# A change to a kernel

A Trainium2 kernel in raw Bass for eight cores. Each change is traced through the code before it is run; then its result is given, and at the end why.

## The inputs

From the reference program:

~~~python
kernel_name = 'mk_seq_preln_d1_jaxref_2048_fac5c6'
def setup_inputs(seed: int = 0):
    np.random.seed(seed)
    _w = jnp.asarray
    def _L0_attn_setup():
        import jax, jax.numpy as jnp
        import numpy as np
        B, S, E, H, G = (2, 2048, 2048, 16, 4)
        D = E // H
        key = jax.random.key(seed)
        ks = jax.random.split(key, 7)
        scale = 1.0 / np.sqrt(E)
        x = jax.random.normal(ks[0], (B, S, E), dtype=jnp.float32)
        Wq = jax.random.normal(ks[1], (H, E, D), dtype=jnp.float32) * scale
        bq = jax.random.normal(ks[2], (H, D), dtype=jnp.float32) * 0.02
        Wk = jax.random.normal(ks[3], (G, E, D), dtype=jnp.float32) * scale
        bk = jax.random.normal(ks[4], (G, D), dtype=jnp.float32) * 0.02
        Wv = jax.random.normal(ks[5], (G, E, D), dtype=jnp.float32) * scale
        bv = jax.random.normal(ks[6], (G, D), dtype=jnp.float32) * 0.02
        return {'x': x, 'Wq': Wq, 'bq': bq, 'Wk': Wk, 'bk': bk, 'Wv': Wv, 'bv': bv}
    _L0_attn_in = _L0_attn_setup()
    def _L0_ffn_setup():
        import jax, jax.numpy as jnp
        import numpy as np
        EPS = 1e-08
        def rms_norm(x, eps=EPS):
            mean = jnp.mean(x, axis=-1, keepdims=True)
            var = jnp.var(x, axis=-1, keepdims=True)
            return (x - mean) / jnp.sqrt(var + eps)
        def activation_quant(x):
            s = 127.0 / jnp.max(jnp.abs(x), axis=-1, keepdims=True)
            return jnp.clip(jnp.round(s * x), -128, 127) / s
        def ternary_matmul(x, w):
            return jnp.matmul(x, jnp.sign(w).T)
        key = jax.random.key(seed)
        k0, k1, k2, k3 = jax.random.split(key, 4)
        B, S, D, H = (4, 2048, 2048, 8192)
        x = jax.random.normal(k0, (B, S, D), dtype=jnp.float32)
        W_g = jax.random.normal(k1, (H, D), dtype=jnp.float32) * 0.01
        W_u = jax.random.normal(k2, (H, D), dtype=jnp.float32) * 0.01
        W_d = jax.random.normal(k3, (D, H), dtype=jnp.float32) * 0.01
        return {'x': x, 'W_g': W_g, 'W_u': W_u, 'W_d': W_d}
    _L0_ffn_in = _L0_ffn_setup()
    _d = {
        "L0_attn_x": _L0_attn_in["x"],
        "L0_attn_Wq": _L0_attn_in["Wq"],
        "L0_attn_bq": _L0_attn_in["bq"],
        "L0_attn_Wk": _L0_attn_in["Wk"],
        "L0_attn_bk": _L0_attn_in["bk"],
        "L0_attn_Wv": _L0_attn_in["Wv"],
        "L0_attn_bv": _L0_attn_in["bv"],
        "L0_ffn_W_g": _L0_ffn_in["W_g"],
        "L0_ffn_W_u": _L0_ffn_in["W_u"],
        "L0_ffn_W_d": _L0_ffn_in["W_d"],
    }
    _x0 = _d["L0_attn_x"]
    _d["L0_attn_x"] = jax.random.normal(jax.random.fold_in(jax.random.key(seed), 1), (4, 4096, 2048), dtype=_x0.dtype)
    del _x0
    return _d
~~~

## The kernel

This version passes the check below.

~~~python
import numpy as np
import ml_dtypes
import concourse.bass as bass
import concourse.mybir as mybir
from concourse.bass_utils import run_bass_kernel_spmd
F32 = mybir.dt.float32
BF16 = mybir.dt.bfloat16
AX = mybir.AxisListType.X
AF = mybir.ActivationFunctionType
ALU = mybir.AluOpType
BF16NP = ml_dtypes.bfloat16
MAGIC = float(1.5 * 2 ** 23)
EXPC = 16.0
RSQ = float(1.0 / np.sqrt(128.0))
EPS1 = 1e-5
EPS2 = 1e-8
NT = 32
NO = 16
EC = 16
H = 16
G = 4
E = 2048
HT = 64
FH = 8192
NGRP = 2
GT = NO // NGRP
TOK = GT * 128
NQ = 4
DTILE = HT // 4
PERGRP = 2 * HT + NQ * DTILE
NW = NGRP * PERGRP
NSTG = 3
NSG = 4
NETB = 6
def build_program():
    nc = bass.Bass("TRN2", target_bir_lowering=False, dynamic_dma_scratch_size=8192)
    SEM = nc.alloc_semaphore
    d_x = nc.dram_tensor("x_tiles", [NT, 128, E], F32, kind="ExternalInput").ap()
    d_wq = nc.dram_tensor("wq_in", [EC, 128, H * 128], F32, kind="ExternalInput").ap()
    d_wkv = nc.dram_tensor("wkv_in", [EC, 128, 2 * G * 128], F32, kind="ExternalInput").ap()
    d_bq = nc.dram_tensor("bqT", [128, H], F32, kind="ExternalInput").ap()
    d_bk = nc.dram_tensor("bkT", [128, G], F32, kind="ExternalInput").ap()
    d_bv = nc.dram_tensor("bv_bcast", [128, G * 128], F32, kind="ExternalInput").ap()
    d_wg = nc.dram_tensor("w_g", [HT, 128, E], F32, kind="ExternalInput").ap()
    d_wu = nc.dram_tensor("w_u", [HT, 128, E], F32, kind="ExternalInput").ap()
    d_wd = nc.dram_tensor("w_d", [NQ * DTILE, 128, E], F32, kind="ExternalInput").ap()
    d_mask = nc.dram_tensor("mask_tab", [128, 1024], BF16, kind="ExternalInput").ap()
    d_identb = nc.dram_tensor("identb", [128, 128], BF16, kind="ExternalInput").ap()
    d_cst = nc.dram_tensor("cst", [128, 8], F32, kind="ExternalInput").ap()
    d_xln = nc.dram_tensor("xln_scr", [NO, 128, E], BF16).ap()
    d_x1 = nc.dram_tensor("x1_scr", [NO, 128, E], F32).ap()
    d_xq = nc.dram_tensor("xq_scr", [NO, 128, E], BF16).ap()
    d_out = nc.dram_tensor("out", [NO, 128, E], F32, kind="ExternalOutput").ap()
    S0 = (nc.sbuf_base + 31) // 32 * 32
    at = [S0]
    def const(name, shape, dt, size):
        t = nc.alloc_sbuf_tensor_at(name, shape, dt, offset=at[0])
        at[0] += (size + 31) // 32 * 32
        return t
    identb = const("identb_sb", [128, 128], BF16, 256)
    bqT = const("bqT_sb", [128, H], F32, 64)
    bkT = const("bkT_sb", [128, G], F32, 16)
    cst = const("cst_sb", [128, 8], F32, 32)
    stats = const("stats", [128, 24], F32, 96)
    st = const("st", [128, 32], F32, 128)
    qstats = const("qstats", [128, 24], F32, 96)
    qs = const("qs", [128, 16], F32, 64)
    rden = const("rden", [128, 4], F32, 16)
    W = S0 + 1536
    K = W + 65536
    V = K + 32768
    P = V + NT * G * 129 * 2
    assert at[0] <= W and P + 88064 <= nc.sbuf_usable_end
    def SB(name, cols, dt, off):
        return nc.alloc_sbuf_tensor_at(name, [128, cols], dt, offset=off)
    Wq = SB("Wq", EC * H * 128, BF16, W)
    Kt = [SB(f"Kt{g}", NT * 128, BF16, K + 8192 * g) for g in range(G)]
    Vt = SB("Vt", NT * G * 129, BF16, V)
    Wkv = SB("Wkv", EC * 1024, BF16, P)
    xst = [SB(f"xst{i}", E, F32, P + 32768 + 8192 * i) for i in range(3)]
    xtm = [SB(f"xln_tm{i}", E, BF16, P + 57344 + 4096 * i) for i in range(2)]
    xfm = [SB(f"xln_fm{i}", 2 * E, BF16, P + 65536 + 8192 * i) for i in range(2)]
    bvb = SB("bvb", G * 128, F32, P + 81920)
    msk = SB("msk", 1024, BF16, P + 83968)
    Q = [SB(f"Q{i}", H * 128, BF16, P + 4096 * i) for i in range(2)]
    etb = [SB(f"etb{i}", 1024, BF16, P + 8192 + 2048 * i) for i in range(NETB)]
    zt = SB("zt", E, F32, P + 20480)
    xqt = SB("xq_tm", E, BF16, P + 28672)
    xr = [SB(f"xr{i}", E, F32, P + 32768 + 8192 * i) for i in range(2)]
    xqf = [SB(f"xqf{i}", E, BF16, P + 49152 + 4096 * i) for i in range(2)]
    xlo = [SB(f"xlo{i}", E, BF16, P + 57344 + 4096 * i) for i in range(2)]
    xqT = SB("xqT", GT * E, BF16, W)
    stg = [SB(f"stg{i}", E, F32, W + 32768 + 8192 * i) for i in range(NSTG)]
    sg_at = [W + 57344, W + 61440, P + 65536, P + 69632]
    sg = [SB(f"sg{i}", E, BF16, sg_at[i]) for i in range(NSG)]
    pT = SB("pT", HT * TOK, BF16, K)
    gsb = [SB(f"g_sb{i}", TOK, BF16, P + 73728 + 2048 * i) for i in range(2)]
    x1s = [SB(f"x1s{i}", 512, F32, P + 77824 + 2048 * i) for i in range(4)]
    Wkv3 = Wkv[:].rearrange("p (c n) -> p c n", c=EC)
    Wq3 = Wq[:].rearrange("p (c n) -> p c n", c=EC)
    Vt4 = Vt[:].rearrange("p (t g d) -> p t g d", t=NT, g=G)
    xqT3 = xqT[:].rearrange("p (t n) -> p t n", t=GT)
    psum0 = (nc.psum_base, nc.psum_top)
    PS = nc.alloc_psum_tensor
    xtr = [PS(f"xtr{i}", [128, E], BF16) for i in range(2)]
    kvp = [PS(f"kvp{i}", [128, 512], F32) for i in range(4)]
    nc.psum_base, nc.psum_top = psum0
    s2 = [PS(f"s2_{i}", [128, 1024], F32) for i in range(2)]
    o_ps = PS("o_ps", [128, 1024], F32)
    qb = [PS(f"qb{i}", [128, 512], F32) for i in range(2)]
    nc.psum_base, nc.psum_top = psum0
    gps, ups = [], []
    for i in range(2):
        gps.append(PS(f"g_ps{i}", [128, TOK], F32))
        ups.append(PS(f"u_ps{i}", [128, TOK], F32))
    nc.psum_base, nc.psum_top = psum0
    dps = [PS(f"d_ps{i}", [128, 512], F32) for i in range(8)]
    def o_head(h):
        c = 512 * (h // 2) + 129 * (h % 2)
        return o_ps[:, c:c + 128], o_ps[:, c:c + 129]
    den = o_ps[:].rearrange("p (b c) -> p b c", b=2)[:, :, 0:258].rearrange(
        "p b (h d) -> p b h d", d=129)[:, :, :, 128:129]
    units = []
    for j in range(NO):
        for g in range(G):
            for i, kp in enumerate([j] + list(range(j))):
                units.append((j, g, i, kp))
    NU = len(units)
    def u0(j, g):
        return 2 * j * (j + 1) + g * (j + 1)
    fill = [("q", 0, g) for g in range(G)]
    for j in range(NO):
        for g in range(G):
            if g == 2 and j >= 2:
                fill += [("x", j - 2, 0), ("x", j - 2, 1)]
            if j + 1 < NO:
                fill.append(("q", j + 1, g))
    fill += [("x", j, half) for j in (NO - 2, NO - 1) for half in range(2)]
    nth = {f: m for m, f in enumerate(fill)}
    NF = len(fill)
    def atoms(j, i):
        n = j + 1
        return [a for a, where in enumerate((0, 0, n // 3, 2 * n // 3)) if where == i]
    c_in = SEM("consts_loaded")
    ones_ok = SEM("ones_set")
    wkv_in = SEM("wkv_loaded")
    wq_in = SEM("wq_loaded")
    x_in = [SEM(f"xst{i}_loaded") for i in range(3)]
    bn_ok = SEM("bn_stats_done")
    mv_ok = SEM("mean_var_done")
    sd_ok = SEM("std_done")
    rs_ok = SEM("rstd_done")
    nm_ok = SEM("negmr_done")
    norm_ok = SEM("xln_tm_done")
    xtr_ok = SEM("xtr_done")
    fm_ok = SEM("xln_fm_done")
    kvp_ok = SEM("kv_piece_done")
    vev_ok = SEM("v_evicted")
    kev_ok = SEM("k_evicted")
    xln_out = [SEM(f"xln_fm{i}_stored") for i in range(2)]
    xlo_in = [SEM(f"xlo{i}_loaded") for i in range(2)]
    xr_in = [SEM(f"xr{i}_loaded") for i in range(2)]
    fil_ok = SEM("fill_done")
    fev_ok = SEM("fill_evicted")
    s_ok = SEM("scores_done")
    exp_ok = SEM("exp_done")
    mk_ok = SEM("masked")
    pv_ok = SEM("pv_done")
    rd_ok = SEM("rden_done")
    x1_ok = SEM("x1_done")
    x1_out = [SEM(f"xr{i}_stored") for i in range(2)]
    bn2_ok = SEM("bn2_stats_done")
    mv2_ok = SEM("mean_var2_done")
    pool_ok = SEM("pool_step_done")
    z_ok = SEM("z_done")
    am_ok = SEM("absmax_done")
    ram_ok = SEM("absmax_recip_done")
    sc_ok = SEM("quant_scales_done")
    rnd_ok = SEM("z_rounded")
    xqt_ok = SEM("xq_tm_done")
    xq_out = [SEM(f"xqf{i}_stored") for i in range(2)]
    xqT_in = SEM("xqT_loaded")
    w_in = [SEM(f"stg{i}_loaded") for i in range(NSTG)]
    sg_ok = SEM("weights_signed")
    tile_ok = SEM("weight_tile_used")
    si_ok = SEM("silu_done")
    p_ok = SEM("p_done")
    d_ok = SEM("down_bank_done")
    ev_ok = SEM("out_slice_done")
    sl_in = [SEM(f"x1s{i}_loaded") for i in range(4)]
    o_out = [SEM(f"x1s{i}_stored") for i in range(4)]
    def used(n):
        grp, i = n // PERGRP, n % PERGRP
        return (PERGRP - NQ) * grp + i + 1 - max(0, i - 2 * HT + 1) // DTILE
    def w_src(n):
        i = n % PERGRP
        if i < 2 * HT:
            return (d_wg, d_wu)[i % 2][i // 2]
        return d_wd[i - 2 * HT]
    with nc.Block() as block:
        @block.sync
        def _(y):
            for sb_t, src in ((identb, d_identb), (bqT, d_bq), (bkT, d_bk), (cst, d_cst),
                              (bvb, d_bv), (msk, d_mask)):
                y.dma_start(out=sb_t[:], in_=src).then_inc(c_in, 16)
            for t in range(3):
                y.dma_start(out=xst[t][:], in_=d_x[t]).then_inc(x_in[t], 16)
            for t in range(NT):
                if t + 3 < NT:
                    y.wait_ge(norm_ok, t + 1)
                    y.dma_start(out=xst[t % 3][:], in_=d_x[t + 3]).then_inc(x_in[t % 3], 16)
                if t % 2 == 0:
                    j = t // 2
                    y.wait_ge(fm_ok, t + 1)
                    y.dma_start(out=d_xln[j], in_=xfm[j % 2][:, 0:E]).then_inc(xln_out[j % 2], 16)
            def load_xlo(j):
                y.wait_ge(xln_out[j % 2], 16 * (j // 2 + 1))
                y.dma_start(out=xlo[j % 2][:], in_=d_xln[j]).then_inc(xlo_in[j % 2], 16)
            def load_w(n):
                if n >= NSTG:
                    y.wait_ge(sg_ok, n - NSTG + 1)
                y.dma_start(out=stg[n % NSTG][:], in_=w_src(n)).then_inc(w_in[n % NSTG], 16)
            def store_xqf(j):
                y.wait_ge(fev_ok, nth["x", j, 1] + 1)
                y.dma_start(out=d_xq[j], in_=xqf[j % 2][:]).then_inc(xq_out[j % 2], 16)
            def load_xqT(grp):
                y.wait_ge(xq_out[0], 16 * GT // 2 * (grp + 1))
                y.wait_ge(xq_out[1], 16 * GT // 2 * (grp + 1))
                y.dma_start(out=xqT3, in_=d_xq[GT * grp:GT * grp + GT].transpose([1, 0, 2])
                            ).then_inc(xqT_in, 16)
            y.wait_ge(xtr_ok, NT)
            load_xlo(0)
            load_xlo(1)
            y.wait_ge(norm_ok, NT)
            for j in range(2):
                y.dma_start(out=xr[j][:], in_=d_x[2 * j]).then_inc(xr_in[j], 16)
            for j in range(NO):
                if j + 2 < NO:
                    y.wait_ge(fil_ok, nth["q", j, 3] + 1)
                    load_xlo(j + 2)
                if j >= 2:
                    store_xqf(j - 2)
                if j == NO - 1:
                    load_w(3)
                y.wait_ge(x1_ok, G * (j + 1))
                y.dma_start(out=d_x1[j], in_=xr[j % 2][:]).then_inc(x1_out[j % 2], 16)
                if j + 2 < NO:
                    y.wait_ge(x1_out[j % 2], 16 * (j // 2 + 1))
                    y.wait_ge(z_ok, j + 1)
                    y.dma_start(out=xr[j % 2][:], in_=d_x[2 * (j + 2)]).then_inc(xr_in[j % 2], 16)
                if j == NO - 2:
                    y.wait_ge(fil_ok, nth["q", NO - 1, 3] + 1)
                    for n in range(NSTG):
                        load_w(n)
                    load_xqT(0)
            store_xqf(NO - 2)
            for n in range(4, 7):
                load_w(n)
            store_xqf(NO - 1)
            for n in range(7, NW):
                if n == 2 * HT + 8:
                    y.wait_ge(tile_ok, 2 * HT)
                    load_xqT(1)
                load_w(n)
        @block.gpsimd
        def _(gp):
            gp.memset(Vt4[:, :, :, 128:129], 1.0).then_inc(ones_ok, 1)
            for c in range(EC):
                gp.dma_start(out=Wkv3[:, c, :], in_=d_wkv[c]).then_inc(wkv_in, 16)
            for c in range(EC):
                gp.wait_ge(fm_ok, c + 2)
                gp.dma_start(out=Wq3[:, c, :], in_=d_wq[c]).then_inc(wq_in, 16)
            gp.wait_ge(c_in, 16 * 6)
            for j in range(NO):
                k = 7 * j
                gp.wait_ge(mv2_ok, j + 1)
                gp.tensor_tensor(qs[:, 2:3], qs[:, 1:2], cst[:, 1:2], ALU.add).then_inc(pool_ok, 1)
                gp.wait_ge(pool_ok, k + 1)
                gp.tensor_tensor(qs[:, 3:4], qs[:, 2:3], cst[:, 0:1], ALU.pow).then_inc(pool_ok, 1)
                gp.wait_ge(pool_ok, k + 2)
                gp.tensor_tensor(qs[:, 4:5], qs[:, 3:4], qs[:, 3:4], ALU.mult).then_inc(pool_ok, 1)
                gp.wait_ge(pool_ok, k + 3)
                gp.tensor_tensor(qs[:, 5:6], qs[:, 4:5], qs[:, 1:2], ALU.mult).then_inc(pool_ok, 1)
                gp.wait_ge(pool_ok, k + 4)
                gp.tensor_tensor(qs[:, 6:7], qs[:, 5:6], cst[:, 2:3], ALU.add).then_inc(pool_ok, 1)
                gp.wait_ge(pool_ok, k + 5)
                gp.tensor_tensor(qs[:, 7:8], qs[:, 6:7], cst[:, 0:1], ALU.pow).then_inc(pool_ok, 1)
                gp.wait_ge(pool_ok, k + 6)
                gp.tensor_tensor(qs[:, 8:9], qs[:, 3:4], qs[:, 7:8], ALU.mult).then_inc(pool_ok, 1)
            def load_slice(s):
                if s >= 4:
                    gp.wait_ge(o_out[s % 4], 16 * (s // 4))
                grp, q, t = s // 32, s // 8 % 4, s % 8
                gp.dma_start(out=x1s[s % 4][:], in_=d_x1[GT * grp + t][:, 512 * q:512 * q + 512]
                             ).then_inc(sl_in[s % 4], 16)
            def store_slice(s):
                grp, q, t = s // 32, s // 8 % 4, s % 8
                gp.wait_ge(ev_ok, s + 1)
                gp.dma_start(out=d_out[GT * grp + t][:, 512 * q:512 * q + 512], in_=x1s[s % 4][:]
                             ).then_inc(o_out[s % 4], 16)
            gp.wait_ge(x1_out[0], 16 * NO // 2)
            gp.wait_ge(x1_out[1], 16 * NO // 2)
            gp.wait_ge(mk_ok, G * NO)
            NS = NGRP * NQ * 8
            for s in range(4):
                load_slice(s)
            for b in range(0, NS, 4):
                for s in range(b, b + 4):
                    store_slice(s)
                if b + 4 < NS:
                    for s in range(b + 4, b + 8):
                        load_slice(s)
            for i in range(4):
                gp.wait_ge(o_out[i], 16 * NS // 4)
        @block.vector
        def _(v):
            def bn(t):
                v.wait_ge(x_in[t % 3], 16 * (t // 3 + 1))
                for c in range(4):
                    i = v.bn_stats(stats[:, 6 * c:6 * c + 6], xst[t % 3][:, 512 * c:512 * c + 512])
                i.then_inc(bn_ok, 1)
                v.wait_ge(bn_ok, t + 1)
                v.bn_aggr(st[:, 8 * (t % 4):8 * (t % 4) + 2], stats[:]).then_inc(mv_ok, 1)
            def rstd(t):
                b = 8 * (t % 4)
                v.wait_ge(sd_ok, t + 1)
                v.reciprocal(st[:, b + 3:b + 4], st[:, b + 2:b + 3]).then_inc(rs_ok, 1)
                v.wait_ge(rs_ok, t + 1)
                v.tensor_scalar(st[:, b + 4:b + 5], st[:, b:b + 1], st[:, b + 3:b + 4], -1.0,
                                ALU.mult, ALU.mult).then_inc(nm_ok, 1)
            def fm(t):
                v.wait_ge(xtr_ok, t + 1)
                if t >= 4:
                    v.wait_ge(kvp_ok, 6 * (t // 2 - 1))
                    if t % 2 == 0:
                        v.wait_ge(xln_out[t // 2 % 2], 16 * (t // 4))
                v.tensor_copy(xfm[t // 2 % 2][:, E * (t % 2):E * (t % 2) + E], xtr[t % 2][:]
                              ).then_inc(fm_ok, 1)
            def vev(t):
                idx = 6 * (t // 2) + t % 2
                v.wait_ge(kvp_ok, idx + 1)
                v.tensor_tensor(Vt4[:, t, :, 0:128],
                                kvp[idx % 4][:].rearrange("p (g d) -> p g d", g=G),
                                bvb[:].rearrange("p (g d) -> p g d", g=G), ALU.add
                                ).then_inc(vev_ok, 1)
            for j in range(-2, NT // 2):
                for h in range(2):
                    if j >= 0:
                        if j == 0 and h == 0:
                            v.wait_ge(c_in, 16 * 6)
                            v.wait_ge(ones_ok, 1)
                        vev(2 * j + h)
                    if 2 * j + 4 + h < NT:
                        bn(2 * j + 4 + h)
                    if 0 <= 2 * j + 2 + h < NT:
                        fm(2 * j + 2 + h)
                    if 2 * j + 4 + h < NT:
                        rstd(2 * j + 4 + h)
            def q_evict(j, g):
                m = nth["q", j, g]
                v.wait_ge(fil_ok, m + 1)
                v.tensor_tensor(Q[j % 2][:, 512 * g:512 * g + 512].rearrange("p (h q) -> p h q", h=4),
                                qb[m % 2][:].rearrange("p (h q) -> p h q", h=4),
                                bqT[:, 4 * g:4 * g + 4].unsqueeze(2).broadcast_to([128, 4, 128]),
                                ALU.add).then_inc(fev_ok, 1)
            def xq_evict(j):
                for half in range(2):
                    m = nth["x", j, half]
                    v.wait_ge(fil_ok, m + 1)
                    if j >= 2 and half == 0:
                        v.wait_ge(xq_out[j % 2], 16 * (j // 2))
                    v.tensor_copy(xqf[j % 2][:, 1024 * half:1024 * half + 1024],
                                  qb[m % 2][:].bitcast(BF16)).then_inc(fev_ok, 1)
            def mask(j, g):
                v.wait_ge(exp_ok, u0(j, g) + 1)
                e = etb[u0(j, g) % NETB]
                v.tensor_tensor(e[:], e[:], msk[:], ALU.mult).then_inc(mk_ok, 1)
            def x1(j, g):
                v.wait_ge(pv_ok, u0(j, g) + j + 1)
                v.reciprocal(rden[:].rearrange("p (b h d) -> p b h d", b=2, d=1), den).then_inc(rd_ok, 1)
                v.wait_ge(rd_ok, G * j + g + 1)
                if g == 0:
                    v.wait_ge(xr_in[j % 2], 16 * (j // 2 + 1))
                for h in range(4):
                    cs = slice(512 * g + 128 * h, 512 * g + 128 * h + 128)
                    i = v.scalar_tensor_tensor(xr[j % 2][:, cs], o_head(h)[0], rden[:, h:h + 1],
                                               xr[j % 2][:, cs], ALU.mult, ALU.add)
                i.then_inc(x1_ok, 1)
            def quant(j, piece):
                x = xr[j % 2]
                if piece == 0:
                    v.wait_ge(x1_ok, G * (j + 1))
                    for c in range(4):
                        i = v.bn_stats(qstats[:, 6 * c:6 * c + 6], x[:, 512 * c:512 * c + 512])
                    i.then_inc(bn2_ok, 1)
                    v.wait_ge(bn2_ok, j + 1)
                    v.bn_aggr(qs[:, 0:2], qstats[:]).then_inc(mv2_ok, 1)
                elif piece == 1:
                    v.wait_ge(pool_ok, 7 * (j + 1))
                    v.tensor_scalar(zt[:], x[:], qs[:, 0:1], qs[:, 8:9],
                                    ALU.subtract, ALU.mult).then_inc(z_ok, 1)
                elif piece == 2:
                    v.wait_ge(z_ok, j + 1)
                    v.reduce_max(qs[:, 9:10], zt[:], axis=AX,
                                 apply_absolute_value=True).then_inc(am_ok, 1)
                    v.wait_ge(am_ok, j + 1)
                    v.reciprocal(qs[:, 10:11], qs[:, 9:10]).then_inc(ram_ok, 1)
                    v.tensor_scalar(qs[:, 12:13], qs[:, 9:10], float(1.0 / 127.0), None, ALU.mult)
                    v.wait_ge(ram_ok, j + 1)
                    v.tensor_scalar(qs[:, 11:12], qs[:, 10:11], 127.0, None,
                                    ALU.mult).then_inc(sc_ok, 1)
                else:
                    v.wait_ge(sc_ok, j + 1)
                    v.tensor_scalar(zt[:], zt[:], qs[:, 11:12], MAGIC,
                                    ALU.mult, ALU.add).then_inc(rnd_ok, 1)
                    v.wait_ge(rnd_ok, j + 1)
                    if j >= 1:
                        v.wait_ge(fil_ok, nth["x", j - 1, 1] + 1)
                    v.tensor_scalar(xqt[:], zt[:], MAGIC, qs[:, 12:13],
                                    ALU.subtract, ALU.mult).then_inc(xqt_ok, 1)
            for g in range(G):
                q_evict(0, g)
            for j in range(NO):
                for g in range(G):
                    mask(j, g)
                    if j >= 1:
                        quant(j - 1, g)
                    if g == 2 and j >= 2:
                        xq_evict(j - 2)
                    if j + 1 < NO:
                        q_evict(j + 1, g)
                    x1(j, g)
            xq_evict(NO - 2)
            for piece in range(4):
                quant(NO - 1, piece)
            xq_evict(NO - 1)
            for grp in range(NGRP):
                for ht in range(HT):
                    k, n = HT * grp + ht, PERGRP * grp + 2 * ht
                    v.wait_ge(tile_ok, used(n + 1))
                    v.wait_ge(si_ok, k + 1)
                    if k == 32:
                        for i in range(2):
                            v.wait_ge(x1_out[i], 16 * NO // 2)
                            v.wait_ge(xq_out[i], 16 * NO // 2)
                    v.tensor_tensor(pT[:, TOK * ht:TOK * ht + TOK], ups[ht % 2][:], gsb[ht % 2][:],
                                    ALU.mult).then_inc(p_ok, 1)
                for s in range(32 * grp, 32 * grp + 32):
                    v.wait_ge(d_ok, s + 1)
                    v.wait_ge(sl_in[s % 4], 16 * (s // 4 + 1))
                    v.tensor_tensor(x1s[s % 4][:], dps[s % 8][:], x1s[s % 4][:],
                                    ALU.add).then_inc(ev_ok, 1)
        @block.scalar
        def _(s):
            def norm(t):
                b = 8 * (t % 4)
                s.wait_ge(mv_ok, t + 1)
                s.activation(st[:, b + 2:b + 3], st[:, b + 1:b + 2], AF.Sqrt,
                             bias=cst[:, 1:2]).then_inc(sd_ok, 1)
                s.wait_ge(nm_ok, t + 1)
                if t >= 2:
                    s.wait_ge(xtr_ok, t - 1)
                s.activation(xtm[t % 2][:], xst[t % 3][:], AF.Identity, bias=st[:, b + 4:b + 5],
                             scale=st[:, b + 3:b + 4]).then_inc(norm_ok, 1)
            def kev(j, g):
                idx = 6 * j + 2 + g
                s.wait_ge(kvp_ok, idx + 1)
                s.activation(Kt[g][:, 256 * j:256 * j + 256], kvp[idx % 4][:, 0:256], AF.Identity,
                             bias=bkT[:, g:g + 1]).then_inc(kev_ok, 1)
            def sign(n):
                s.wait_ge(w_in[n % NSTG], 16 * (n // NSTG + 1))
                if n >= NSG:
                    grp, i = (n - NSG) // PERGRP, (n - NSG) % PERGRP - 2 * HT
                    if i >= 0 and i % DTILE == DTILE - 1:
                        s.wait_ge(d_ok, 32 * grp + 8 * (i // DTILE + 1))
                    else:
                        s.wait_ge(tile_ok, used(n - NSG))
                s.activation(sg[n % NSG][:], stg[n % NSTG][:], AF.Sign).then_inc(sg_ok, 1)
            s.wait_ge(c_in, 16 * 6)
            for j in range(-2, NT // 2):
                if 2 * j + 4 < NT:
                    norm(2 * j + 4)
                if j >= 0:
                    kev(j, 0)
                if 2 * j + 5 < NT:
                    norm(2 * j + 5)
                if j >= 0:
                    for g in range(1, G):
                        kev(j, g)
            for u, (j, g, i, kp) in enumerate(units):
                s.wait_ge(s_ok, u + 1)
                if u >= NETB:
                    s.wait_ge(pv_ok, u - NETB + 1)
                s.activation(etb[u % NETB][:], s2[u % 2][:], AF.Exp, bias=-EXPC,
                             scale=RSQ).then_inc(exp_ok, 1)
                if j == NO - 1 and i == j and g >= 1:
                    sign(g - 1)
            sign(3)
            for grp in range(NGRP):
                for ht in range(HT):
                    k, n = HT * grp + ht, PERGRP * grp + 2 * ht
                    s.wait_ge(tile_ok, used(n))
                    if k >= 2:
                        s.wait_ge(p_ok, k - 1)
                    s.activation(gsb[ht % 2][:], gps[ht % 2][:], AF.Silu).then_inc(si_ok, 1)
                    sign(n + NSG)
                    sign(n + NSG + 1)
                for n in range(PERGRP * grp + 2 * HT + NSG, min(NW, PERGRP * (grp + 1) + NSG)):
                    sign(n)
        @block.tensor
        def _(te):
            def tr(t):
                te.wait_ge(norm_ok, t + 1)
                if t >= 2:
                    te.wait_ge(fm_ok, t - 1)
                for c in range(EC):
                    i = te.transpose(xtr[t % 2][:, 128 * c:128 * c + 128],
                                     xtm[t % 2][:, 128 * c:128 * c + 128], identb[:])
                i.then_inc(xtr_ok, 1)
            def piece_free(idx):
                if idx >= 4:
                    j, i = (idx - 4) // 6, (idx - 4) % 6
                    if i < 2:
                        te.wait_ge(vev_ok, 2 * j + i + 1)
                    else:
                        te.wait_ge(kev_ok, 4 * j + i - 1)
            def v_piece(t):
                idx = 6 * (t // 2) + t % 2
                te.wait_ge(fm_ok, t + 1)
                piece_free(idx)
                for c in range(EC):
                    o = E * (t % 2) + 128 * c
                    i = te.matmul(kvp[idx % 4][:], xfm[t // 2 % 2][:, o:o + 128],
                                  Wkv3[:, c, 512:1024], start=(c == 0), stop=(c == EC - 1))
                i.then_inc(kvp_ok, 1)
            def k_piece(j, g):
                idx = 6 * j + 2 + g
                piece_free(idx)
                x2 = xfm[j % 2][:].rearrange("p (t n) -> p t n", t=2)
                for c in range(EC):
                    i = te.matmul(kvp[idx % 4][:, 0:256].rearrange("p (t n) -> p t n", t=2),
                                  Wkv3[:, c, 128 * g:128 * g + 128], x2[:, :, 128 * c:128 * c + 128],
                                  start=(c == 0), stop=(c == EC - 1))
                i.then_inc(kvp_ok, 1)
            te.wait_ge(c_in, 16 * 6)
            tr(0)
            tr(1)
            te.wait_ge(wkv_in, 16 * EC)
            for j in range(NT // 2):
                v_piece(2 * j)
                if 2 * j + 2 < NT:
                    tr(2 * j + 2)
                v_piece(2 * j + 1)
                k_piece(j, 0)
                if 2 * j + 3 < NT:
                    tr(2 * j + 3)
                for g in range(1, G):
                    k_piece(j, g)
            def bank_free(m):
                if m >= 2:
                    te.wait_ge(fev_ok, m - 1)
            def q_atom(j, g, a):
                m = nth["q", j, g]
                if a == 0:
                    bank_free(m)
                    te.wait_ge(xlo_in[j % 2], 16 * (j // 2 + 1))
                h = 4 * g + a
                for c in range(EC):
                    i = te.matmul(qb[m % 2][:, 128 * a:128 * a + 128], Wq3[:, c, 128 * h:128 * h + 128],
                                  xlo[j % 2][:, 128 * c:128 * c + 128],
                                  start=(c == 0), stop=(c == EC - 1))
                if a == 3:
                    i.then_inc(fil_ok, 1)
            def xq_tr(j):
                te.wait_ge(xqt_ok, j + 1)
                for half in range(2):
                    m = nth["x", j, half]
                    bank_free(m)
                    ps = qb[m % 2][:].bitcast(BF16)
                    for c in range(8):
                        cc = 8 * half + c
                        i = te.transpose(ps[:, 128 * c:128 * c + 128],
                                         xqt[:, 128 * cc:128 * cc + 128], identb[:])
                    i.then_inc(fil_ok, 1)
            def qk(u):
                j, g, i, kp = units[u]
                if i == 0:
                    te.wait_ge(fev_ok, nth["q", j, g] + 1)
                if u >= 2:
                    te.wait_ge(exp_ok, u - 1)
                for half in range(2):
                    kt = 2 * kp + half
                    ins = te.matmul(s2[u % 2][:, 512 * half:512 * half + 512],
                                    Kt[g][:, 128 * kt:128 * kt + 128],
                                    Q[j % 2][:, 512 * g:512 * g + 512], start=True, stop=True)
                ins.then_inc(s_ok, 1)
            def pv(u):
                j, g, i, kp = units[u]
                te.wait_ge(exp_ok, u + 1)
                if i == 0:
                    n = G * j + g
                    te.wait_ge(mk_ok, n + 1)
                    if n >= 1:
                        te.wait_ge(x1_ok, n)
                for half in range(2):
                    kt = 2 * kp + half
                    for h in range(4):
                        ins = te.matmul(o_head(h)[1],
                                        etb[u % NETB][:, 512 * half + 128 * h:512 * half + 128 * h + 128],
                                        Vt4[:, kt, g, :],
                                        start=(i == 0 and half == 0 and h % 2 == 0),
                                        stop=(i == j and half == 1 and h % 2 == 1))
                ins.then_inc(pv_ok, 1)
            te.wait_ge(vev_ok, NT)
            te.wait_ge(kev_ok, G * NT // 2)
            te.wait_ge(wq_in, 16 * EC)
            te.wait_ge(ones_ok, 1)
            for g in range(G):
                for a in range(4):
                    q_atom(0, g, a)
            qk(0)
            qk(1)
            for u, (j, g, i, kp) in enumerate(units):
                if i == 0 and g == 2 and j >= 2:
                    xq_tr(j - 2)
                if j + 1 < NO:
                    for a in atoms(j, i):
                        q_atom(j + 1, g, a)
                pv(u)
                if u + 2 < NU:
                    qk(u + 2)
            xq_tr(NO - 2)
            def w_tile(n):
                te.wait_ge(sg_ok, n + 1)
                return sg[n % NSG]
            for grp in range(NGRP):
                te.wait_ge(xqT_in, 16 * (grp + 1))
                for ht in range(HT):
                    k = HT * grp + ht
                    if k == 1:
                        xq_tr(NO - 1)
                    for which, ps in enumerate((gps[ht % 2], ups[ht % 2])):
                        n = PERGRP * grp + 2 * ht + which
                        w = w_tile(n)
                        if ht >= 2:
                            te.wait_ge((si_ok, p_ok)[which], k - 1)
                        elif grp == 1:
                            te.wait_ge(ev_ok, 32 * grp - 6 + 4 * ht + 2 * which)
                        elif ht == 1 and which == 0:
                            te.wait_ge(x1_ok, G * NO)
                        elif ht == 1:
                            te.wait_ge(fev_ok, NF)
                        for hf in range(2):
                            for c in range(EC):
                                i = te.matmul(
                                    ps[:, 512 * hf:512 * hf + 512].rearrange("p (t n) -> p t n", t=4),
                                    w[:, 128 * c:128 * c + 128],
                                    xqT3[:, 4 * hf:4 * hf + 4, 128 * c:128 * c + 128],
                                    start=(c == 0), stop=(c == EC - 1))
                        i.then_inc(tile_ok, 1)
                for q in range(NQ):
                    for it in range(DTILE):
                        n = PERGRP * grp + 2 * HT + DTILE * q + it
                        w = w_tile(n)
                        if q == 0:
                            te.wait_ge(p_ok, HT * grp + min(HT, 4 * it + 4))
                        for t in range(8):
                            if it == 0 and q == 0:
                                te.wait_ge((si_ok, p_ok)[t // 2 % 2], HT * grp + HT - 1 + t // 4)
                            elif it == 0:
                                te.wait_ge(ev_ok, 32 * grp + 8 * (q - 1) + t + 1)
                            for cc in range(4):
                                hc = 4 * it + cc
                                i = te.matmul(dps[t][:], pT[:, TOK * hc + 128 * t:TOK * hc + 128 * t + 128],
                                              w[:, 512 * cc:512 * cc + 512],
                                              start=(it == 0 and cc == 0),
                                              stop=(it == DTILE - 1 and cc == 3))
                            if it == DTILE - 1:
                                i.then_inc(d_ok, 1)
                        if it < DTILE - 1:
                            i.then_inc(tile_ok, 1)
    return nc
def _prep_inputs(x_b, par, shared):
    m = dict(shared)
    x = x_b.reshape(NO, 2, 128, E)
    m["x_tiles"] = np.ascontiguousarray(x[:, ::-1] if par else x).reshape(NT, 128, E)
    tab = np.zeros((128, 2, 4, 128), dtype=BF16NP)
    tri = (np.arange(128)[:, None] <= np.arange(128)[None, :]).astype(BF16NP)
    tab[:, 0] = tri[:, None, :]
    tab[:, 1] = float(par)
    m["mask_tab"] = np.ascontiguousarray(tab.reshape(128, 1024))
    return m
def _shared(Wq, bq, Wk, bk, Wv, bv, Wg, Wu, Wd):
    m = {}
    m["wq_in"] = np.ascontiguousarray(
        Wq.reshape(H, EC, 128, 128).transpose(1, 2, 0, 3).reshape(EC, 128, H * 128))
    wkv = np.concatenate([Wk, Wv], axis=0)
    m["wkv_in"] = np.ascontiguousarray(
        wkv.reshape(2 * G, EC, 128, 128).transpose(1, 2, 0, 3).reshape(EC, 128, 2 * G * 128))
    m["bqT"] = np.ascontiguousarray(bq.T)
    m["bkT"] = np.ascontiguousarray(bk.T)
    m["bv_bcast"] = np.ascontiguousarray(np.broadcast_to(bv.reshape(1, G * 128), (128, G * 128)))
    for name, w in (("w_g", Wg), ("w_u", Wu)):
        m[name] = np.ascontiguousarray(
            w.reshape(HT, 128, EC, 128).transpose(0, 3, 2, 1).reshape(HT, 128, E))
    m["w_d"] = np.ascontiguousarray(
        Wd.reshape(NQ, 512, DTILE, 4, 128).transpose(0, 2, 4, 3, 1).reshape(NQ * DTILE, 128, E))
    m["identb"] = np.eye(128, dtype=BF16NP)
    cc = np.zeros((128, 8), dtype=np.float32)
    cc[:, 0] = -0.5
    cc[:, 1] = EPS1
    cc[:, 2] = EPS2
    m["cst"] = cc
    return m
def kernel(L0_attn_x, L0_attn_Wq, L0_attn_bq, L0_attn_Wk, L0_attn_bk,
           L0_attn_Wv, L0_attn_bv, L0_ffn_W_g, L0_ffn_W_u, L0_ffn_W_d):
    x = np.asarray(L0_attn_x, dtype=np.float32)
    B, S, _ = x.shape
    nc = build_program()
    shared = _shared(*[np.asarray(a, np.float32) for a in
                       (L0_attn_Wq, L0_attn_bq, L0_attn_Wk, L0_attn_bk, L0_attn_Wv, L0_attn_bv,
                        L0_ffn_W_g, L0_ffn_W_u, L0_ffn_W_d)])
    in_maps = [_prep_inputs(x[c // 2], c % 2, shared) for c in range(8)]
    res = run_bass_kernel_spmd(nc, in_maps, core_ids=list(range(8)))
    out = np.empty((B, S, E), dtype=np.float32)
    for c in range(8):
        b, par = c // 2, c % 2
        out[b].reshape(NT, 128, E)[par::2] = np.asarray(res.results[c]["out"]).reshape(NO, 128, E)
    return out
~~~

## The check

Each version is built for the chip and then run in the instruction-level simulator with its race detector on. The run must end, and the outputs must be finite and agree with the reference within bounds. A version can fail by a data race, a semaphore race, a deadlock, NaN or inf, wrong values, a read of memory that it has not written, or a refusal by the build. The simulator fills memory that was never written with NaN and refuses most reads of bytes that still belong to an earlier tile.

## Change 1, to the kernel above

~~~diff
--- before.py
+++ after.py
@@ -138,12 +138,17 @@
     fill += [("x", j, half) for j in (NO - 2, NO - 1) for half in range(2)]
     nth = {f: m for m, f in enumerate(fill)}
     NF = len(fill)
+    pieces = [("v", t, 0) for t in range(4)] + [("k", j, g) for j in range(2) for g in range(G)]
+    for j in range(2, NT // 2):
+        pieces += [("v", 2 * j, 0), ("v", 2 * j + 1, 0)] + [("k", j, g) for g in range(G)]
+    pidx = {p: m for m, p in enumerate(pieces)}
     def atoms(j, i):
         n = j + 1
         return [a for a, where in enumerate((0, 0, n // 3, 2 * n // 3)) if where == i]
     c_in = SEM("consts_loaded")
     ones_ok = SEM("ones_set")
-    wkv_in = SEM("wkv_loaded")
+    wv_in = [SEM(f"wv{i}_loaded") for i in range(4)]
+    wk_in = SEM("wk_loaded")
     wq_in = SEM("wq_loaded")
     x_in = [SEM(f"xst{i}_loaded") for i in range(3)]
     bn_ok = SEM("bn_stats_done")
@@ -200,10 +205,11 @@
     with nc.Block() as block:
         @block.sync
         def _(y):
+            y.dma_start(out=xst[0][:], in_=d_x[0]).then_inc(x_in[0], 16)
             for sb_t, src in ((identb, d_identb), (bqT, d_bq), (bkT, d_bk), (cst, d_cst),
                               (bvb, d_bv), (msk, d_mask)):
                 y.dma_start(out=sb_t[:], in_=src).then_inc(c_in, 16)
-            for t in range(3):
+            for t in range(1, 3):
                 y.dma_start(out=xst[t][:], in_=d_x[t]).then_inc(x_in[t], 16)
             for t in range(NT):
                 if t + 3 < NT:
@@ -264,11 +270,16 @@
                 load_w(n)
         @block.gpsimd
         def _(gp):
+            wkv = d_wkv.rearrange("c p n -> p c n")
+            for i in range(4):
+                gp.dma_start(out=Wkv3[:, 4 * i:4 * i + 4, 512:1024],
+                             in_=wkv[:, 4 * i:4 * i + 4, 512:1024]).then_inc(wv_in[i], 16)
+            for i in range(4):
+                gp.dma_start(out=Wkv3[:, 4 * i:4 * i + 4, 0:512],
+                             in_=wkv[:, 4 * i:4 * i + 4, 0:512]).then_inc(wk_in, 16)
             gp.memset(Vt4[:, :, :, 128:129], 1.0).then_inc(ones_ok, 1)
             for c in range(EC):
-                gp.dma_start(out=Wkv3[:, c, :], in_=d_wkv[c]).then_inc(wkv_in, 16)
-            for c in range(EC):
-                gp.wait_ge(fm_ok, c + 2)
+                gp.wait_ge(fm_ok, 4 + 3 * c // 2)
                 gp.dma_start(out=Wq3[:, c, :], in_=d_wq[c]).then_inc(wq_in, 16)
             gp.wait_ge(c_in, 16 * 6)
             for j in range(NO):
@@ -331,13 +342,13 @@
             def fm(t):
                 v.wait_ge(xtr_ok, t + 1)
                 if t >= 4:
-                    v.wait_ge(kvp_ok, 6 * (t // 2 - 1))
+                    v.wait_ge(kvp_ok, pidx["k", t // 2 - 2, G - 1] + 1)
                     if t % 2 == 0:
                         v.wait_ge(xln_out[t // 2 % 2], 16 * (t // 4))
                 v.tensor_copy(xfm[t // 2 % 2][:, E * (t % 2):E * (t % 2) + E], xtr[t % 2][:]
                               ).then_inc(fm_ok, 1)
             def vev(t):
-                idx = 6 * (t // 2) + t % 2
+                idx = pidx["v", t, 0]
                 v.wait_ge(kvp_ok, idx + 1)
                 v.tensor_tensor(Vt4[:, t, :, 0:128],
                                 kvp[idx % 4][:].rearrange("p (g d) -> p g d", g=G),
@@ -349,7 +360,11 @@
                         if j == 0 and h == 0:
                             v.wait_ge(c_in, 16 * 6)
                             v.wait_ge(ones_ok, 1)
-                        vev(2 * j + h)
+                        if j != 1:
+                            vev(2 * j + h)
+                        elif h == 0:
+                            vev(2)
+                            vev(3)
                     if 2 * j + 4 + h < NT:
                         bn(2 * j + 4 + h)
                     if 0 <= 2 * j + 2 + h < NT:
@@ -463,7 +478,7 @@
                 s.activation(xtm[t % 2][:], xst[t % 3][:], AF.Identity, bias=st[:, b + 4:b + 5],
                              scale=st[:, b + 3:b + 4]).then_inc(norm_ok, 1)
             def kev(j, g):
-                idx = 6 * j + 2 + g
+                idx = pidx["k", j, g]
                 s.wait_ge(kvp_ok, idx + 1)
                 s.activation(Kt[g][:, 256 * j:256 * j + 256], kvp[idx % 4][:, 0:256], AF.Identity,
                              bias=bkT[:, g:g + 1]).then_inc(kev_ok, 1)
@@ -519,22 +534,24 @@
                 i.then_inc(xtr_ok, 1)
             def piece_free(idx):
                 if idx >= 4:
-                    j, i = (idx - 4) // 6, (idx - 4) % 6
-                    if i < 2:
-                        te.wait_ge(vev_ok, 2 * j + i + 1)
+                    kind, t, g = pieces[idx - 4]
+                    if kind == "v":
+                        te.wait_ge(vev_ok, t + 1)
                     else:
-                        te.wait_ge(kev_ok, 4 * j + i - 1)
+                        te.wait_ge(kev_ok, G * t + g + 1)
             def v_piece(t):
-                idx = 6 * (t // 2) + t % 2
+                idx = pidx["v", t, 0]
                 te.wait_ge(fm_ok, t + 1)
                 piece_free(idx)
                 for c in range(EC):
+                    if t == 0 and c % 4 == 0:
+                        te.wait_ge(wv_in[c // 4], 16)
                     o = E * (t % 2) + 128 * c
                     i = te.matmul(kvp[idx % 4][:], xfm[t // 2 % 2][:, o:o + 128],
                                   Wkv3[:, c, 512:1024], start=(c == 0), stop=(c == EC - 1))
                 i.then_inc(kvp_ok, 1)
             def k_piece(j, g):
-                idx = 6 * j + 2 + g
+                idx = pidx["k", j, g]
                 piece_free(idx)
                 x2 = xfm[j % 2][:].rearrange("p (t n) -> p t n", t=2)
                 for c in range(EC):
@@ -545,8 +562,19 @@
             te.wait_ge(c_in, 16 * 6)
             tr(0)
             tr(1)
-            te.wait_ge(wkv_in, 16 * EC)
-            for j in range(NT // 2):
+            v_piece(0)
+            v_piece(1)
+            tr(2)
+            v_piece(2)
+            tr(3)
+            v_piece(3)
+            te.wait_ge(wk_in, 16 * 4)
+            for j in range(2):
+                for g in range(G):
+                    k_piece(j, g)
+                    if g % 2:
+                        tr(2 * j + 4 + g // 2)
+            for j in range(2, NT // 2):
                 v_piece(2 * j)
                 if 2 * j + 2 < NT:
                     tr(2 * j + 2)
~~~

### Trace

**Step 1. The diff, in order.**
- Setup: a `pieces` list and its index `pidx` are added. `wkv_in` becomes `wv_in[0..3]` and `wk_in`.
- sync: the load of `xst[0]` moves ahead of the six constant loads.
- gpsimd: `Wkv` arrives in four V DMAs, then four K DMAs. The `ones_ok` memset follows them. The `Wq` waits become `4 + 3 * c // 2` on `fm_ok`.
- vector: `fm` waits on `pidx`, `vev` indexes by `pidx`, and `vev(2)`, `vev(3)` both run at j=1, h=0.
- scalar: `kev` indexes by `pidx`.
- tensor: `piece_free` looks up `pieces`, and `v_piece(0)` waits on `wv_in`. The first two passes over j are written out by hand with their own `tr` calls, and the loop starts at 2.

**Step 2. The numbering of pieces.** v0..v3 are 0..3, k(0,g) is 4+g and k(1,g) is 8+g. From j=2, v(2j) is 12+6(j-2)=6j, so the old numbers return. The issue order on the tensor queue is v0, v1, v2, v3, k(0,0..3), k(1,0..3), v4, v5, k(2,0..3) and so on, which matches the list. The four `kvp` banks are taken modulo 4. Piece 4 waits `vev_ok` 1, piece 6 waits `vev_ok` 3, piece 8 waits `kev_ok` 1 and piece 12 waits `kev_ok` 5, each being the evictor of the piece four earlier. Vector evicts v0..v3 in order and scalar evicts the k pieces in order, so these counts name the right evictions.

**Step 3. The weight loads.** Is each DMA legal, and is each slice loaded before use? Destination `Wkv3[:, 4i:4i+4, 512:1024]` has partitions in dim 0 and later dims within the row; its source is permuted to the same shape. It casts F32 to BF16, which the Trainium skill's DMA page assigns to GpSimd. `v_piece(0)` waits `wv_in[c // 4]` at c=0, 4, 8, 12, and later pieces follow on the same queue. Each `wv_in` has one DMA, so 16 is complete. `wk_in` is waited at 64, the full total of its four. The old `wkv_in` has no remaining reader. Closed.

**Step 4. Other small moves.** `xst[0]` has its own semaphore, so its position does not matter. The `Wq` region is disjoint from `Wkv`, and the last threshold is 4+45//2=26, below 32. The memset still signals `ones_ok`, which both vector and tensor await.

**Step 5. `fm` and the reuse of `xfm`.** At t=4, `xfm[0]` is overwritten after `kvp_ok` ≥ 8, that is after k(0,3), its last reader on the tensor queue. At t=6 the value is 12, after k(1,3); at t=8 it is 18, after k(2,3). `k_piece(1, g)` relies on `v_piece(2)` and `v_piece(3)` having waited `fm_ok` 3 and 4 earlier on the queue, which they do.

**Step 6. Does the opening deadlock?** The tensor queue runs tr0, tr1, v0, v1, tr2, v2, tr3, v3, k(0,0), k(0,1), tr4, k(0,2), k(0,3), tr5, k(1,0), k(1,1), tr6, k(1,2), k(1,3), tr7.
- k(0,2) needs `vev(2)`, which stands after `rstd(5)`. That needs norm(5), which stands after `kev(0, 0)`; k(0,0) was issued earlier.
- tr6 needs `norm_ok` 7 and `fm_ok` 5. fm(4) needs `xtr_ok` 5 and `kvp_ok` 8, both already on the way. norm(6) follows `kev(0, 3)`, which needs 8 pieces.
- tr7 needs norm(7), behind `kev(1, 0)` with `kvp_ok` 9, and fm(5), which needs `xtr_ok` 6.
All can proceed, so there is no cycle.

**Step 7. The transposes by tile number.** `tr(2 * j + 4 + g // 2)` at j=0 gives 4 (g=1) and 5 (g=3). At j=1 it gives 6 and 7. The remaining loop now starts at j=2 and its body is unchanged: `v_piece(2 * j)`, then `tr(2 * j + 2)`, which is tr(6). Later, `tr(2 * j + 3)` is tr(7). Does some line skip these two? The only conditions are `if 2 * j + 2 < NT` and `if 2 * j + 3 < NT`, and 6 < 32 and 7 < 32. So tiles 6 and 7 are transposed twice.

**Step 8. Is the second tr(6) ordered with its neighbours?** It waits `norm_ok` ≥ 7 and `fm_ok` ≥ 5. Both were already met for the first tr(6), so nothing new holds it. It writes `xtr[0]` in PSUM and reads `xtm[0]`.

The reader of `xtr[0]` is fm(6). It waits `xtr_ok` 7, met by the first tr(6); `kvp_ok` 12; and `xln_out[1]` 16. On the vector queue it follows vev(4), which waits `kvp_ok` 13, and bn(8). So fm(6) may start once v4 has completed, just as the second tr(6) is issued directly after v4. The tensor side does not wait for `fm_ok` 7, and the vector side does not wait for `xtr_ok` beyond 7. A PE write and a DVE read of the same two banks are therefore unordered. The Trainium skill's PSUM page says such an overlap on one bank and quadrant raises a collision error and is not arbitrated.

**Step 9. The other end, `xtm[0]`.** norm(8) overwrites it after `xtr_ok` ≥ 7, again satisfied by the first tr(6), while the second tr(6) may still read it. If norm(8) wins, tile 8's values are transposed under tile 6's number.

**Step 10. Later trips.** `xtr_ok` runs ahead by up to two from here: the second tr(6) makes 9 and the second tr(7) makes 10. `fm(8)` waits 9, so it can read `xtr[0]` before the real tr(8) writes it. `fm(31)` waits 32, while the total reaches 34. Waits are met early and never starve, so a hang does not follow; wrong values could follow on some schedules, but after the race.

**Step 11. Weighing.** The index map, weight loads and opening order hold. The repeated tr(6) and tr(7) are certain to be issued, and the first of them is unordered with fm(6) on `xtr[0]` and with norm(8) on `xtm[0]`. The race detector should report that before any output can be compared, so a data race is the forecast.

Verdict before the run: it fails with a data race (chance of passing: 3 in 100).

### Result

The version failed with a data race.

~~~text
PsumBankConflict: PSUM bank conflict (core 0): DVE READ(xtr0) and the earlier PE WRITE(xtr0) both use PSUM bank 0, partitions 0-31, and nothing orders them: the earlier instruction is PE instruction #344 and engine DVE is only synchronized with PE instructions through #336.
Prior Instruction I-7722 :  PE Matmult out=[dt.bfloat16@xtr0_set+896:[[2048, 128], [1, 128]]] in=[dt.bfloat16@identb_sb_43_set:[[128, 128], [1, 128]], dt.bfloat16@xln_tm0_62_set+896:[[2048, 128], [1, 128]]] start_tensor_calc=True stop_tensor_calc=True is_transpose=True tile_size=(128, 128) tile_position=(0, 0) 
Current Instruction I-1784 : DVE TensorCopy out=[dt.bfloat16@xln_fm1_65_set:[[4096, 128], [1, 2048]]] in=[dt.bfloat16@xtr0_set:[[2048, 128], [1, 2048]]]  update:S[xln_fm_done]++1
~~~

## Trying a fix

Steps 7 and 8 found it. Eight transposed tiles, four V pieces and eight K pieces are 320 matmuls; `v_piece(4)` ends at #336, which `vev(4)` awaited. PE #344, at +896, is therefore c=7 of the repeated `tr(6)`; the DVE copy is `fm(6)`.

~~~diff
--- before.py
+++ after.py
@@ -577,9 +577,9 @@
             for j in range(2, NT // 2):
                 v_piece(2 * j)
-                if 2 * j + 2 < NT:
+                if 8 <= 2 * j + 2 < NT:
                     tr(2 * j + 2)
                 v_piece(2 * j + 1)
                 k_piece(j, 0)
-                if 2 * j + 3 < NT:
+                if 8 < 2 * j + 3 < NT:
                     tr(2 * j + 3)
                 for g in range(1, G):
~~~

Tiles 0 to 7 are transposed before the loop, and the loop now resumes with 8 and 9 at j=3, so `xtr_ok` again counts tiles and ends at 32. `fm(6)` and `norm(8)` get their counts from the only `tr(6)`. At j=2 no transpose is needed: `v_piece(6)` needs `fm(6)`, behind `vev(4)` alone. The risk is a hidden fault in the reordered opening; the recounted waits show none. Chance of passing: 93 in 100.

The patched version passed the check.

The run confirms the repair in the simulator; the patched version was not run on a chip. It cures the fault: each tile is transposed once, no wait is added, and the early `tr(6)` and `tr(7)` stay. No part of the change is given up. Calls two tiles ahead in the loop, `tr(2 * j + 4)` and `tr(2 * j + 5)`, are another place, untried. "behind `vev(4)` alone" is false: `fm(6)` also follows `bn(8)` and waits `xtr_ok` 7, `kvp_ok` 12 and `xln_out[1]` 16.

## Why change 1 failed

The rule comes from the code: `xtr_ok` counts `tr` calls, and t+1 names tile t only if each tile is transposed once, in order. The earlier kernel, with `tr(0)` and `tr(1)` ahead of a loop that starts at tile 2, kept that. A chip would be harmed on overlap: the Trainium skill's PSUM page says a TensorE write and a VectorE read on one bank and quadrant raise a collision and mostly return wrong data (not run).

The trace in hindsight. Step 7 decided it, and step 8 named the pair that the run reported. The second hazards, `norm(8)` on `xtm[0]` in step 9 and `fm(8)` running early in step 10, are not in the message and were not run alone. The patched version lacks both, since it issues each `tr(t)` once. It also passes with the piece numbering and weight loads of steps 2 to 5 and the opening order of step 6, the early tr(6) and tr(7) included, in the simulator.

To carry over. When a loop's first trips are written out by hand with work moved earlier, list every call by tile number across the seam. Where the waits name tile t by the count t+1, each tile must appear once and in order; otherwise the waits have to be renumbered with the calls.
